# A change to a kernel

A Trainium2 kernel in raw Bass. Each change is traced through the code before it is run; then its result is given, and at the end why.

## The inputs

From the reference program:

~~~python
kernel_name = 'mk_adaln_d2_jaxref_r8_752cd1'
~~~

The reference program's inputs, by name, type and shape:

~~~text
L0_attn_x: float32 [4, 256, 256]
L0_attn_Wq: float32 [256, 2048]
L0_attn_Wk: float32 [256, 2048]
L0_attn_Wv: float32 [256, 2048]
L0_attn_Wz: float32 [256, 2048]
L0_attn_Wa: float32 [256, 16]
L0_attn_Wb: float32 [256, 16]
L0_attn_conv_q_w: float32 [2048, 4]
L0_attn_conv_k_w: float32 [2048, 4]
L0_attn_conv_v_w: float32 [2048, 4]
L0_attn_norm_w: float32 [2048]
L0_attn_Wout: float32 [2048, 256]
L0_ffn_lut: float32 [16]
L0_ffn_gate_idx: int32 [688, 256]
L0_ffn_up_idx: int32 [688, 256]
L0_ffn_down_idx: int32 [256, 688]
L0_c: float32 [4, 256]
L0_wmod: float32 [256, 1536]
L1_attn_wq_codes: float32 [256, 2048]
L1_attn_wq_scales: float32 [8, 2048]
L1_attn_bq: float32 [2048]
L1_attn_wk_codes: float32 [256, 2048]
L1_attn_wk_scales: float32 [8, 2048]
L1_attn_bk: float32 [2048]
L1_attn_wv_codes: float32 [256, 2048]
L1_attn_wv_scales: float32 [8, 2048]
L1_attn_bv: float32 [2048]
L1_attn_wo_codes: float32 [2048, 256]
L1_attn_wo_scales: float32 [64, 256]
L1_attn_bo: float32 [256]
L1_ffn_norm_w: float32 [256]
L1_ffn_gate_w: float32 [32, 256]
L1_ffn_w13: float32 [32, 256, 256]
L1_ffn_w2: float32 [32, 128, 256]
L1_ffn_shared_gate_w: float32 [256, 128]
L1_ffn_shared_up_w: float32 [256, 128]
L1_ffn_shared_down_w: float32 [128, 256]
L1_c: float32 [4, 256]
L1_wmod: float32 [256, 1536]
~~~

## The kernel

This version passes the check below. Parts that the changes do not touch are left out, as marked.

~~~python
from contextlib import ExitStack
import concourse.bass as bass
from concourse import mybir
ALU = mybir.AluOpType
ACT = mybir.ActivationFunctionType
AX = mybir.AxisListType
F32 = mybir.dt.float32
F32R = mybir.dt.float32r
I32 = mybir.dt.int32
U32 = mybir.dt.uint32
P = 128
B, S, D = 4, 256, 256
T = B * S
KC = D // P
NT = T // P
HN = NT // 2
H, HD, TAPS = 16, 128, 4
PAD = TAPS - 1
WIDE = P + TAPS
BAND = NT * WIDE
INTER, LUT = 688, 16
MT = -(-INTER // P)
UPC = KC * INTER
LUTC = 2 * UPC + MT * D
LW = LUTC // H
LPRE, LPOST = 2 * LW, 6 * LW
LC = 336
LCH = -(-LUTC // LC)
# ... lines 29 to 42 left out
assert sorted(LATE_NTH) == list(range(WRING + AHEAD, E))
assert LW * H == LUTC and HD == P
C_ID, C_ONE, C_INV, C_STRICT, C_MASK, C_SEAM, C_COS, C_SIN, C_IOTA, C_TOK = 0, 128, 256, 384, 512, 640, 643, 899, 1155, 1187
C_SEL = 1195
C_ALL = C_SEL + 4 * NT - 1
M_CW, M_NW, M_WBA, M_BQKV, M_BO, M_RMS, M_GW = 0, 192, 208, 272, 320, 322, 324
M_ALL = 324 + KC * E
REUSED = {"moe_T": "a0_q", "moe_x_hi": "a0_k", "moe_x_lo": "a0_v", "moe_ahead": "a0_w_hi", "moe_w_hi": "a0_ssq", "moe_w_lo": "a0_ssq_s", "moe_up_0": "a0_z", "moe_up_1": "a0_S", "moe_act": "a0_A",
# ... lines 51 to 57 stand in the diff
    ctx = ExitStack()
    slot_rows = nc.dram_tensor("slot_rows", (SLOTS, ROW), F32, kind="Internal").ap()
    out_rows = nc.dram_tensor("out_rows", (T * TOPK, D), F32, kind="Internal").ap()
    sq_rows = nc.dram_tensor("sq_rows", (P, T), F32, kind="Internal").ap()
    bands = nc.dram_tensor("bands", (2, P, BAND), F32, kind="Internal").ap()
    named = {}
    def sg(name):
        name = REUSED.get(name, name)
        if name not in named:
            named[name] = ctx.enter_context(nc.semaphore(name))
        return named[name]
    def norm(tag, step, k=KC - 1):
        order = [t for t in ("n0a", "n0b", "r0", "n1a", "n1b", "n2a", "n2b", "n3a", "n4a", "n3b", "n4b")
                 if t not in {"mean": "r0 n4a n4b", "centred": "r0 n4a n4b", "scaled": "r0 n4a n4b", "out": "r0 n4a n4b", "sq": "r0",
                              "var": "r0", "std": "n0a n0b r0 n1a n1b n2a n2b"}.get(step, "").split()]
        if step in ("centred", "sq", "scaled", "out"):
            return sg("norm_" + step), order.index(tag) * KC + k + 1
        return sg("norm_" + step), order.index(tag) + 1
    def at(name, n):
        return sg(name), n + (H if name in REUSED else 0)
# ... lines 78 to 87 left out
        return sg(f"moe_w{LATE_NTH[e] % WRING}"), 16 * (LATE_NTH[e] // WRING + 2)
    def rows_back(j, n):
        return loaded_last(f"moe_xb{2 * j + n}" if j < TOPK - 1 else f"moe_w{n}")
    def scattered(e):
        return [(sg(f"moe_sc{r}"), 32 * ((e - r) // RING + 1)) for r in range(RING)]
    def sb(name, cols, dt=F32):
        return ctx.enter_context(nc.sbuf_tensor(name, [P, cols], dt))[:, :]
    def twice(name, cols):
        with nc.sbuf_tensor(name, [P, cols], F32) as t:
            plain = t[:, :]
        return plain, sb(name + "_r", cols, F32R)
    with ctx:
        psum = ctx.enter_context(nc.psum_tensor("psum", [P, 8 * 512], F32))[:, :]
        def bank(i, n=512):
            return psum[:, i * 512:i * 512 + n]
        x_t, h_t = sb("x_t", KC * T), sb("h_t", KC * T)
        cst, par_in = sb("cst", C_ALL), sb("par_in", M_ALL)
        G, halves = twice("G", H * T + LUTC)
        lut_w, lut_w_r = G[:, H * T:H * T + LUTC], halves[:, H * T:H * T + LUTC]
        nowhere, nil = sb("nowhere", ROW), sb("nil", D)
        lut_idx = lut_w.bitcast(I32)
        ident, ones, inv_d = cst[:, C_ID:C_ID + P], cst[:, C_ONE:C_ONE + P], cst[:, C_INV:C_INV + P]
        strict = cst[:, C_STRICT:C_STRICT + P]
        half_scale, seam = 0.5 * SCALE, cst[:, C_SEAM:C_SEAM + PAD]
        cos_t, sin_t = cst[:, C_COS:C_COS + S], cst[:, C_SIN:C_SIN + S]
        iota_e, tok_id = cst[:, C_IOTA:C_IOTA + E], cst[:, C_TOK:C_TOK + NT]
        small = sb("small", 680)
        used = [0]
        def few(n):
            v = small[:, used[0]:used[0] + n]
            used[0] += n
            assert used[0] <= 640
            return v
        mod = [few(6 * KC * B), few(6 * KC * B)]
        msgn, mabs = few(6 * KC * B), few(6 * KC * B)
        stat, rstd, neg_half = few(NT), few(NT), few(2 * NT)
        ct = [few(KC * B), few(KC * B)]
# ... lines 125 to 127 left out
        lags = few(NT * TAPS)
        ga_bo = few(KC * B)
        eps5, eps6 = few(1), few(1)
        nmax, rsum, rinv = few(8), few(8), few(8)
        lut, lut_step = few(LUT), few(PAIRS)
        tok4 = few(NT)
        std, scale4, gate_rms = few(NT), few(NT), few(KC * E)
        ARENA = 24832
        arena, arena_r = twice("arena", ARENA)
        def carve(*sizes, base=0, of=arena):
            o, v = base, []
            for n in sizes:
                v.append(of[:, o:o + n])
                o += n
            assert o <= ARENA, o
            return v
        UW = B * (S + PAD)
        (uq, uk, uv, cq, ck, cv0, cv1, qr, kr, sqq, sqk, ze, A,
         gm0, gm1, v_tok, zo, gates, swq, swk, wh0, wh1, wz) = carve(
            UW, UW, UW, T, T, T, T, T + TAPS, T, T, T, T, BAND,
            BAND, BAND, T, T + T // 2, H * NT * TAPS, T, T, QKV, QKV, 2 * KC * P)
# ... lines 149 to 153 left out
        at_w = 3 * UW + 13 * T + T // 2 + TAPS + 3 * BAND + H * NT * TAPS
        wl0, wl1, wz_lo, w_hi0, w_hi1, wz_hi = carve(QKV, QKV, 2 * KC * P, QKV, QKV, 2 * KC * P, base=at_w, of=arena_r)
        w_lo, w_hi = [wl0, wl1], [w_hi0, w_hi1]
        wmod = [G[:, 0:KC * 6 * D], G[:, 4 * T:4 * T + KC * 6 * D]]
        ba_sb = G[0:2 * H, 6 * T:7 * T + PAD]
        n0_c, n0_sq, n0_d = [kr, sqk], [sqq, ze], [v_tok, A]
        ln_c, ln_sq, ln_b = carve(KC * T, KC * T, T)
        lv0, lv1, lb0, lb1 = carve((PAIRS - 1) * LC, (PAIRS - 1) * LC, LC, LC)
        lut_v, lut_b0 = [lv0, lv1], [lb0.bitcast(I32), lb1.bitcast(I32)]
        lut_bits = gm0[:, 0:3 * LC]
# ... lines 164 to 169 stand in the diff
        (qh0, qh1, ql0, ql1, k_h, k_l, vh0, vh1, vl0, vl1) = carve(*[T] * 10, of=arena_r)
        p0, p1 = carve(512, 512, base=10 * T)
        pt_h, pt_l = carve(4 * 512, 4 * 512, base=11 * T, of=arena_r)
        code, scl, w10, w11 = carve(QKV, QKV, QKV, QKV, base=15 * T)
        wqh0, wqh1, wql0, wql1 = carve(QK, QK, QK, QK, base=15 * T + 4 * QKV, of=arena_r)
        (wo_c,) = carve(H * D, base=15 * T + 4 * QKV + 4 * QK)
        wo_s = G[:, 12 * T:12 * T + H * D]
        hh_h, hh_l = lut_w_r[:, 0:KC * T], lut_w_r[:, KC * T:2 * KC * T]
        g_h, g_l = halves[:, 0:KC * T], halves[:, KC * T:2 * KC * T]
# ... lines 179 to 181 left out
        (xr, we0, we1, we2, we3) = carve(KC * T, EW, EW, EW, EW, base=5 * T)
        we = [we0, we1, we2, we3]
        moe_tiles = carve(*[2 * ROW] * RING, *[CAP] * 4, *[2 * D] * RING, T, D, base=10 * T)
# ... lines 185 to 188 left out
        w4, place = carve(NT * TOPK, 2 * E, base=at_x)
        e_halves = carve(*[2 * CAP] * 4, *[2 * D] * 4, base=at_x + NT * TOPK + 2 * E, of=arena_r)
        x_h, x_l, w_h, w_l = e_halves[0:2], e_halves[2:4], e_halves[4:6], e_halves[6:8]
        names = ("eq", "prod", "lg", "ex", "mk", "rank", "val", "far", "m8", "mi", "mif", "slot_f", "slot_i", "mx", "sm", "less", "nth")
        routes = carve(*[TOPK * HN * E, TOPK * HN * E, *[HN * E] * 6, HN * 8, HN * 8, HN * 8, HN * TOPK, HN * TOPK, HN, HN, HN * TOPK * TOPK, HN * TOPK] * 2,
                       E, NT * ROW, EW, base=10 * T)
        *routes, caps, xt, wsh = routes
        route = [dict(zip(names, routes[0:len(names)])), dict(zip(names, routes[len(names):]))]
        def carve_g(o, *sizes):
            v = []
            for n in sizes:
                v.append(G[:, o:o + n])
                o += n
            assert o <= H * T
# ... lines 203 to 209 left out
                return w_ahead[e - WRING]
            return we_of(before(e))
        def before(e):
            return e - 10 if e < 27 else e - 27
# ... lines 214 to 219 stand in the diff
            return v.rearrange("p (i t) -> p i t", t=n)
        def half(t, k, n):
            return t[:, k * T + n * 512:k * T + n * 512 + 512]
        def over_cols(v, n):
# ... lines 224 to 226 left out
        def modv(l, w, k, b):
            c = (w * KC + k) * B + b
# ... lines 229 to 239 left out
        def part(t, k):
            return t[:, k * 512:(k + 1) * 512]
        def part_mean_pe(pe, tag, n, at_bank):
            for k in range(KC):
                i = nc.tensor.matmul(bank(at_bank), inv_d, half(x_t, k, n), start=(k == 0), stop=(k == KC - 1))
# ... lines 245 to 255 left out
        def part_square_act(act, tag, c, sq):
            for k in range(KC):
                act.wait_ge(*norm(tag, "centred", k))
                nc.scalar.activation(part(sq, k), part(c, k), ACT.Square).then_inc(norm(tag, "sq")[0], 1)
        def part_centre_dve(dve, tag, n, c, at_bank=4):
            dve.wait_ge(*norm(tag, "mean"))
            for k in range(KC):
                nc.vector.tensor_tensor(part(c, k), half(x_t, k, n), bank(at_bank), ALU.subtract).then_inc(norm(tag, "centred")[0], 1)
# ... lines 264 to 267 left out
        def part_rstd_pool(pool, tag, n):
            pool.wait_ge(*norm(tag, "stat"))
            nc.gpsimd.tensor_tensor(rstd[:, n * HN:(n + 1) * HN], stat[:, n * HN:(n + 1) * HN], neg_half[:, 0:HN], ALU.pow)\
                .then_inc(norm(tag, "rstd")[0], 1)
# ... lines 272 to 275 left out
        def part_scale_dve(dve, tag, c_, at_bank=4):
            dve.wait_ge(*norm(tag, "spread"))
            for k in range(KC):
                nc.vector.tensor_tensor(part(c_, k), part(c_, k), bank(at_bank), ALU.mult).then_inc(norm(tag, "scaled")[0], 1)
# ... lines 280 to 306 left out
        def half_spread_pe(pe, tag, n):
            pe.wait_ge(*norm(tag, "diag"))
            nc.tensor.matmul(bank(4), ones, half(ln_b, 0, n), start=True, stop=True).then_inc(norm(tag, "spread")[0], 1)
        def half_square_act(act, tag, src, n, ready):
            for k in range(KC):
                act.wait_ge(*norm(*ready, k))
                nc.scalar.activation(half(ln_sq, k, n), half(src, k, n), ACT.Square).then_inc(norm(tag, "sq")[0], 1)
# ... lines 314 to 350 left out
        def ffn_bank(n, m, up):
            return bank((6, 7)[up] if (n, m) == (0, 1) else ((0, 3), (1, 2))[m % 2][up])
# ... lines 353 to 392 left out
        def _(sp):
# ... lines 394 to 416 left out
            def scatter(h, par):
                c = bass.ds(h * NT * TAPS, NT * TAPS)
                sp.dma_start(diagonals(par), by_tile(gates[:, c], TAPS)).then_inc(sg(f"a0_lags{par}"), 16)
# ... lines 420 to 456 left out
            sp.dma_start(lut_idx[:, LPRE:LUTC - LPOST].rearrange("p (h c) -> p h c", c=LW),
                         a["idx"].rearrange("h p c -> p h c")).then_inc(again("in_idx_b")[0], 16)
            sp.dma_start(wout[:, H * D // 2:H * D], a["w_out"][:, H * D // 2:H * D]).then_inc(sg("in_wout_b"), 16)
            sp.dma_start(lut_idx[:, LUTC - LPOST:LUTC], a["idx_post"]).then_inc(again("in_idx_c")[0], 16)
            sp.wait_ge(sg("a0_sq_rows"), 16 * H)
            sp.dma_start(sq_in, sq_rows).then_inc(again("in_sq")[0], 16)
            def load1(h):
                sp.dma_start(code, a["qkv_codes"][h]).then_inc(sg("a1_code"), 16)
# ... lines 465 to 474 stand in the diff
                    .then_inc(sg("in_wo"), 16)
            with sp.Fori(1, H) as h:
                sp.wait_ge(sg("a1_wmul"), h)
                load1(h)
# ... lines 479 to 482 left out
            sp.wait_ge(sg("attn_out"), 4 * KC)
# ... lines 484 to 493 left out
            def load_choice(j, parts=2):
                for wait in scattered(E - TOPK + j):
                    sp.wait_ge(*wait)
                for n in range(parts):
                    c = slice(n * NT // parts, (n + 1) * NT // parts)
# ... lines 499 to 522 left out
            for b in range(B):
                sp.wait_ge(sg("y_out"), KC * (b + 1))
                sp.dma_start(out.rearrange("p (k s) -> p k s", k=KC)[:, :, b * S:b * S + S],
                             x_t.rearrange("p (k s) -> p k s", k=KC)[:, :, b * S:b * S + S]).then_inc(sg("out_written"), 16)
            sp.wait_ge(sg("out_written"), 16 * B)
        @block.tensor
        def _(pe):
# ... lines 530 to 550 left out
            def by_halves(dst, w_h, w_l, x_h, x_l, start, stop):
                nc.tensor.matmul(dst, w_l, x_h, start=start, stop=False, skip_group_check=True)
                nc.tensor.matmul(dst, w_h, x_l, start=False, stop=False, skip_group_check=True)
                return nc.tensor.matmul(dst, w_h, x_h, start=False, stop=stop, skip_group_check=True)
# ... lines 555 to 575 left out
            def project_q(h, par):
# ... lines 577 to 579 left out
                if since(h, 2):
                    pe.wait_ge(sg("a0_v_tok"), h - 1)
# ... lines 582 to 591 left out
            def turn(h, hh, par, st, zq):
# ... lines 593 to 600 left out
                if 2 in st:
                    pe.wait_ge(sg("a0_sq_k"), h)
                    squared_sums(1, "k").then_inc(sg("a0_ssq"), 1)
                if 1 in st:
                    if since(h, 1):
                        pe.wait_ge(sg("a0_silu_z"), h)
                    if since(h, 2):
                        pe.wait_ge(sg("a0_on_lo"), h - 1)
# ... lines 609 to 616 left out
                if 3 in st:
# ... lines 618 to 620 left out
                    t.then_inc(sg("a0_gT"), 1)
# ... lines 622 to 659 left out
                if 1 in st:
                    pe.wait_ge(sg("a0_sq_q"), h + 1)
# ... lines 662 to 666 left out
                if 2 in st:
                    pe.wait_ge(sg("a0_A"), h)
                    pe.wait_ge(sg("a0_v_tok"), h)
                    pe.wait_ge(sg("a0_silu_z"), evens(h))
# ... lines 671 to 674 left out
                    for i in range(1, NT, 2):
                        c = (i - 1) * WIDE + P
                        m = nc.tensor.matmul(slot(1)[0:PAD, i * P:i * P + P], A[:, c:c + PAD], v_at[:, (i - 1) * P:i * P],
# ... lines 678 to 685 left out
            pe.wait_ge(sg("a0_v_tok"), H)
# ... lines 687 to 689 left out
            for m in range(KC):
                project_out(0, m, range(15, 16)).then_inc(sg("attn_out"), 1)
# ... lines 692 to 695 left out
            half_mean_pe(pe, "n1a", 0, 0)
            project_out(1, 0, range(5, 13))
            part_var_pe(pe, "n1a", fsq)
            project_out(1, 0, range(13, 16)).then_inc(sg("attn_out"), 1)
            project_out(1, 1, range(0, 4))
            part_spread_pe(pe, "n1a", fb)
# ... lines 702 to 723 stand in the diff
            pe.wait_ge(sg("lut_done"), -(-2 * UPC // LC))
            gate_up(0, 0)
            gate_up(0, 1)
            half_mean_pe(pe, "n1b", 1, 1)
            gate_up(0, 2)
            gate_up(0, 3)
            part_var_pe(pe, "n1b", fsq)
# ... lines 731 to 733 left out
            pe.wait_ge(*norm("n1b", "stat"))
            modulation(1, 5, range(6))
            part_spread_pe(pe, "n1b", fb)
            pe.wait_ge(sg("lut_done"), LCH)
            down(0)
            pe.wait_ge(*norm("n1b", "out"))
            gate_up(1, 0)
            gate_up(1, 1)
            half_mean_pe(pe, "n2a", 0, 2)
            gate_up(1, 2)
            gate_up(1, 3)
            part_var_pe(pe, "n2a", gsq)
            gate_up(1, 4)
            gate_up(1, 5)
            part_spread_pe(pe, "n2a", gb)
# ... lines 749 to 834 left out
            pe.wait_ge(sg("a1_womul"), 1)
# ... lines 836 to 887 left out
            for n in range(2):
                for m in range(KC):
                    for h in range(H):
# ... lines 891 to 893 left out
                        if h == H - 1:
                            i.then_inc(sg("attn_out"), 1)
# ... lines 896 to 975 left out
        def _(act):
# ... lines 977 to 981 left out
            def copy_ba():
                act.wait_ge(sg("ba_ps"), 1)
                nc.scalar.activation(ba_sb[:, 0:T], psum[0:2 * H, 4 * 512:4 * 512 + T], ACT.Copy).then_inc(sg("ba_sb"), 1)
# ... lines 985 to 987 left out
            def upper0(h, hh, par):
# ... lines 989 to 991 left out
                nc.scalar.activation(w_hi[par], wh[par][:, 0:QKV], ACT.Copy).then_inc(sg("a0_w_hi"), 1)
            def silu_and_tap(h, w, s, dst):
# ... lines 994 to 1006 left out
                nc.scalar.activation(by_batch(dst), by_batch(u[s])[:, :, 0:S], ACT.Copy,
                                     scale=par_in[:, bass.ds(M_CW + (w * H + h) * TAPS, 1)]).then_inc(sg("a0_tap_" + s), 1)
            def lut_act(c):
                o, n = lut_cols(c)
                act.wait_ge(sg("lut_b0"), c + 1)
                if c >= 2:
                    act.wait_ge(sg("lut_done"), c - 1)
                for p in range(1, PAIRS):
                    i = nc.scalar.activation(lut_v[c % 2][:, (p - 1) * LC:(p - 1) * LC + n], lut_b0[c % 2][:, 0:n], ACT.Identity,
                                             bias=lut[:, 2 * p:2 * p + 1], scale=lut_step[:, p:p + 1])
                i.then_inc(sg("lut_v"), 1)
                act.wait_ge(sg("lut_bits"), c + 1)
                nc.scalar.activation(lut_w[:, o:o + n], lut_b0[c % 2][:, 0:n], ACT.Identity, bias=lut[:, 0:1],
                                     scale=lut_step[:, 0:1]).then_inc(sg("lut_v0"), 1)
            def turn(h, hh, par, st, zq):
                if 3 in st:
                    act.wait_ge(sg("a0_o"), h - 1)
                    act.wait_ge(sg("a0_rqk"), h - 1)
                    for i in range(NT):
                        m = nc.scalar.activation(G[:, bass.ds((h - 2) * T + i * P, P)], slot(1)[:, i * P:i * P + P], ACT.Copy,
                                                 scale=rqk[par][:, i:i + 1])
                        if i == NT // 2 - 1:
                            m.then_inc(sg("a0_on_lo"), 1)
                    m.then_inc(sg("a0_on"), 1)
                    act.wait_ge(sg("a0_on"), h - 1)
                    if is_last(h, H + 1):
                        act.wait_ge(sg("a0_sq_rows"), 16 * (H - 1))
                    nc.scalar.activation(v_tok, G[:, bass.ds(h * T - KC * T, T)], ACT.Square).then_inc(sg("a0_sqo"), 1)
                if 4 in st:
                    upper0(h + 1, hh + par, 1 - par)
                if 1 in st:
                    if par == 0:
                        act.wait_ge(sg("a0_wz"), 32 * (hh + 1))
                        nc.scalar.activation(wz_hi, wz, ACT.Copy).then_inc(sg("a0_wz_hi"), 1)
# ... lines 1041 to 1045 left out
                if 3 in st:
                    act.wait_ge(sg("a0_gT"), h - 1)
# ... lines 1048 to 1057 left out
                if 1 in st:
# ... lines 1059 to 1062 left out
                    if since(h, 2):
                        act.wait_ge(sg("a0_gT"), h - 1)
# ... lines 1065 to 1067 left out
                    i.then_inc(sg("a0_silu_z"), 1)
                if is_last(h):
                    lut_act(0)
                if 2 in st:
                    act.wait_ge(sg("a0_vT"), h)
                    if since(h, 2) and not is_last(h):
                        act.wait_ge(sg("a0_sq_rows"), 16 * (h - 1))
                    act.wait_ge(sg("a0_rqk"), h)
                    for i in range(NT):
                        c = slice(i * P, i * P + P)
                        m = nc.scalar.activation((v_last if is_last(h) else v_tok)[:, c], slot(0)[:, c], ACT.Copy,
                                                 scale=rqk[1 - par][:, NT + i:NT + i + 1])
                    m.then_inc(sg("a0_v_tok"), 1)
                if is_last(h):
                    lut_act(1)
# ... lines 1083 to 1087 left out
            for n in range(2):
                for k in range(KC):
                    act.wait_ge(*norm(("n0a", "n0b")[n], "out", k))
                    nc.scalar.activation(half(hh_h, k, n), half(h_t, k, n), ACT.Copy).then_inc(sg("in_hi"), 1)
# ... lines 1092 to 1095 left out
            lut_act(3)
            lut_act(4)
            act.wait_ge(*norm("r0", "spread"))
            nc.scalar.activation(rb, psum[:, 4 * 512:4 * 512 + T], ACT.Copy).then_inc(sg("rms_sb"), 1)
# ... lines 1100 to 1107 stand in the diff
                if s >= 2:
                    act.wait_ge(sg("f_h"), s - 1)
                nc.scalar.activation(sgb[s % 2][0:r, :], ffn_bank(n, m, 0)[0:r, :], ACT.Silu).then_inc(sg("f_silu"), 1)
            def upper_in(n):
                for k in range(KC):
                    act.wait_ge(*norm(("n2a", "n2b")[n], "out", k))
                    nc.scalar.activation(half(g_h, k, n), half(h_t, k, n), ACT.Copy).then_inc(sg("in_hi"), 1)
# ... lines 1115 to 1133 stand in the diff
            upper_in(1)
            def turn1(h, hh, par, st):
                old = 1 - par
                def expo(b):
# ... lines 1138 to 1143 left out
                    for i in range(2):
                        e = nc.scalar.activation(prob[b % 2][:, i * S:i * S + S], bank(4 + b % 2)[:, i * S:i * S + S], ACT.Exp,
# ... lines 1146 to 1148 left out
                def pt_upper(b):
                    act.wait_ge(sg("a1_T"), 4 * (h - 1) + b + 1)
                    nc.scalar.activation(pt_h[:, b * 512:b * 512 + 512], bank(6 + b % 2), ACT.Copy).then_inc(sg("a1_pt_hi"), 1)
# ... lines 1152 to 1172 left out
                if 1 in st:
                    act.wait_ge(sg("a1_v"), h + 1)
                    nc.scalar.activation(v_h[par], slot(0) if since(h, 1) else slot(3), ACT.Copy).then_inc(sg("a1_hi"), 1)
# ... lines 1176 to 1191 left out
            def shared_silu(n):
                act.wait_ge(*at("moe_sh_up", 2 * n + 1))
                nc.scalar.activation(half(sgs, 0, n), bank(n), ACT.Silu).then_inc(sg("moe_sh_silu"), 1)
# ... lines 1195 to 1202 left out
            nc.scalar.activation(wov_t[0:E, :], psum[0:E, 6 * 512:6 * 512 + T], ACT.Copy).then_inc(sg("moe_wov_sb"), 1)
            def rows_e(e):
# ... lines 1205 to 1207 left out
                nc.scalar.activation(x_h[e % 2], bank(e % 2), ACT.Copy).then_inc(sg("moe_x_hi"), 1)
            def weights_e(e):
# ... lines 1210 to 1212 left out
                nc.scalar.activation(w_h[e % 2], we_of(e)[:, 0:2 * D], ACT.Copy).then_inc(sg("moe_w_hi"), 1)
# ... lines 1214 to 1223 left out
            for e in range(E):
# ... lines 1225 to 1229 left out
                if e % 2:
# ... lines 1231 to 1234 left out
                    nc.scalar.activation(eo[e % RING], bank(7), ACT.Copy).then_inc(sg("moe_eo_1"), 1)
# ... lines 1236 to 1239 left out
            for t in range(NT):
                o = t * TOPK * D
                act.wait_ge(*rows_back(0, t // HN))
                nc.scalar.activation(o4[:, o:o + D], o4[:, o:o + D], ACT.Copy, scale=w4[:, t * TOPK:t * TOPK + 1])\
                    .then_inc(sg("moe_scaled"), 1)
        @block.vector
        def _(dve):
            def modulation(l, at_bank, ws, ps, base):
# ... lines 1248 to 1251 left out
                dve.wait_ge(done, base + 1)
# ... lines 1253 to 1260 left out
                dve.wait_ge(done, base + 2)
                if GA in ws:
# ... lines 1263 to 1266 left out
                    dve.wait_ge(done, base + 3)
# ... lines 1268 to 1271 left out
                    dve.wait_ge(done, base + 4)
# ... lines 1273 to 1303 left out
            def gates_by_lag():
# ... lines 1305 to 1308 left out
                nc.vector.tensor_scalar(lags, ones[:, 0:NT * TAPS], half_scale, None, ALU.mult).then_inc(sg("a_sb"), 1)
# ... lines 1310 to 1336 left out
            def lut_dve(c):
# ... lines 1338 to 1340 left out
                if c:
                    dve.wait_ge(sg("lut_done"), c)
# ... lines 1343 to 1357 left out
                i.then_inc(sg("lut_done"), 1)
            def turn(h, hh, par, st, zq):
# ... lines 1360 to 1378 left out
                if 3 in st:
                    dve.wait_ge(sg("a0_on"), h - 1)
                    z = sz[1 - zq][par]
                    nc.vector.tensor_tensor(z, G[:, bass.ds((h - 2) * T, T)], z, ALU.mult).then_inc(sg("a0_g"), 1)
# ... lines 1383 to 1389 left out
                if is_last(h):
                    dve.wait_ge(sg("in_idx"), 32)
                    dve.wait_ge(sg("a0_rs_k"), H)
# ... lines 1393 to 1397 left out
                if 1 in st:
                    if par == 0:
                        dve.wait_ge(sg("a0_wz_hi"), hh + 1)
                        nc.vector.tensor_tensor(wz_lo, wz, wz_hi.bitcast(F32), ALU.subtract).then_inc(sg("a0_wz_lo"), 1)
# ... lines 1402 to 1408 left out
                if 2 in st:
# ... lines 1410 to 1413 left out
                    half = 6 * WIDE
# ... lines 1415 to 1427 left out
            def attn_half(n):
                dve.wait_ge(sg("rms_sb"), 1)
                for k in range(KC):
                    dve.wait_ge(sg("attn_out"), KC * n + k + 1)
                    nc.vector.tensor_tensor(part(fc, k), out_bank(n, k), rb[:, n * 512:n * 512 + 512], ALU.mult).then_inc(sg("y"), 1)
                dve.wait_ge(sg("y"), KC * (n + 1))
                residual_half(dve, n, GA, lambda k: part(fc, k))
                dve.wait_ge(sg("x_new"), KC * (n + 1))
            def ffn_half(n):
                for k in range(KC):
                    dve.wait_ge(sg("f_down"), KC * n + k + 1)
                residual_half(dve, n, GB, lambda k: bank(6 + k))
                dve.wait_ge(sg("x_new"), KC * (n + 3))
            def product_f(n, m):
                r, s = min(P, INTER - m * P), n * MT + m
                dve.wait_ge(sg("f_u"), s + 1)
                dve.wait_ge(sg("f_silu"), s + 1)
                nc.vector.tensor_tensor(hsb[0:r, m * 512:m * 512 + 512], ffn_bank(n, m, 1)[0:r, :], sgb[s % 2][0:r, :], ALU.mult)\
                    .then_inc(sg("f_h"), 1)
            def lower_in(n):
                for k in range(KC):
# ... lines 1449 to 1454 stand in the diff
            dve.wait_ge(sg("rms_sum"), 1)
            nc.vector.tensor_scalar(stat, stat, 1.0 / (H * HD), 1e-6, ALU.mult, ALU.add).then_inc(norm("r0", "stat")[0], 1)
            lut_dve(3)
# ... lines 1458 to 1462 left out
            part_centre_dve(dve, "n1a", 0, fc)
            lut_dve(6)
            part_stat_dve(dve, "n1a", 0)
            lut_dve(7)
            part_diag_dve(dve, "n1a", 0, fb)
# ... lines 1468 to 1498 stand in the diff
            part_centre_dve(dve, "n2b", 1, gc)
            part_stat_dve(dve, "n2b", 1)
            part_diag_dve(dve, "n2b", 1, gb)
            part_modulate_dve(dve, "n2b", 1, 1, gc, SA, CA)
            lower_in(1)
            def turn1(h, hh, par, st):
                old = 1 - par
                def peak(b):
# ... lines 1507 to 1509 left out
                    nc.vector.tensor_reduce(m, by_tile(bank(4 + b % 2), S), AX.X, ALU.max).then_inc(sg("a1_max"), 1)
                    dve.wait_ge(sg("a1_max"), n + 1)
                    nc.vector.tensor_scalar(m, m, -SCALE, None, ALU.mult).then_inc(sg("a1_nmax"), 1)
                def normed(b):
# ... lines 1514 to 1517 left out
                    for i in range(2):
                        p = prob[b % 2][:, i * S:i * S + S]
                        m = nc.vector.tensor_scalar(p, p, rinv[:, 2 * b + i:2 * b + i + 1], None, ALU.mult)
                    m.then_inc(sg("a1_norm"), 1)
                def lower(n, dst, src, upper, bias=None):
                    dve.wait_ge(sg("a1_hi"), 3 * h + n)
                    if bias is None:
# ... lines 1525 to 1584 left out
            def normed_half(n):
                for k in range(KC):
                    dve.wait_ge(sg("attn_out"), 2 * KC + KC * n + k + 1)
# ... lines 1588 to 1594 left out
            def scaled_half(n):
                dve.wait_ge(*at("moe_xt_ps", 2 * n + 2))
                half_diag_dve(dve, ("n4a", "n4b")[n], n, scale4)
                for k in range(KC):
                    nc.vector.tensor_tensor(half(xr, k, n), half(xr, k, n), bank(4), ALU.mult).then_inc(sg("xrn"), 1)
            def chosen_half(n):
# ... lines 1601 to 1629 left out
                nc.vector.tensor_tensor(by_tile(xt.bitcast(I32), ROW)[:, n * HN:(n + 1) * HN, D:ROW], by_tile(r["rank"], E),
                                        over_cols(tok4[:, n * HN:(n + 1) * HN], E), ALU.add).then_inc(sg("moe_dst"), 1)
                dve.wait_ge(*at("moe_dst", n + 1))
# ... lines 1633 to 1660 left out
            def shared_half(n):
                dve.wait_ge(*at("moe_sh_up", 2 * n + 2))
                dve.wait_ge(*at("moe_sh_silu", n + 1))
                nc.vector.tensor_tensor(half(aas, 0, n), bank(2 + n), half(sgs, 0, n), ALU.mult).then_inc(sg("moe_sh_act"), 1)
            def added_half(n):
                for k in range(KC):
                    dve.wait_ge(*at("moe_sh_down", 2 * n + k + 1))
                    nc.vector.tensor_tensor(half(y0, k, n), bank(2 * k + n), half(h_t, k, n), ALU.add).then_inc(sg("moe_y0"), 1)
# ... lines 1669 to 1682 left out
            def rows_e(e):
# ... lines 1684 to 1686 left out
                nc.vector.tensor_tensor(x_l[e % 2], bank(e % 2), x_h[e % 2].bitcast(F32), ALU.subtract).then_inc(sg("moe_x_lo"), 1)
# ... lines 1688 to 1728 left out
            def choice_added(j, t):
                rows = o4[:, t * TOPK * D:(t + 1) * TOPK * D]
                dve.wait_ge(*rows_back(j, t // HN))
                if j == 1:
                    dve.wait_ge(*at("moe_scaled", t + 1))
# ... lines 1734 to 1753 left out
        def _(pool):
# ... lines 1755 to 1758 left out
            nc.gpsimd.memset(ba_sb[:, T:T + PAD], 0.0).then_inc(sg("ba_sb"), 1)
# ... lines 1760 to 1762 left out
            nc.gpsimd.memset(qr[:, T:T + TAPS], 0.0).then_inc(sg("pool_set"), 1)
# ... lines 1764 to 1767 left out
            def turn(h, hh, par, st):
                if 3 in st:
                    pool.wait_ge(sg("a0_sqo"), h - 1)
                    if since(h, 3):
                        pool.wait_ge(sg("a0_sq_rows"), 16 * (h - 2))
                    nc.gpsimd.dma_start(sq_rows, v_tok, accum_op=ALU.add).then_inc(sg("a0_sq_rows"), 16)
# ... lines 1774 to 1778 left out
                if 1 in st:
                    for s in "qk":
                        pool.wait_ge(sg("a0_rc_" + s), h + 1)
                        pool.wait_ge(sg("a0_rs_" + s), h + 1)
                        for to, of in ((0, 64), (64, 0)):
                            nc.gpsimd.dma_start(rot[s][to:to + 64, :], sw[s][of:of + 64, :], accum_op=ALU.add)\
# ... lines 1785 to 1788 left out
            part_rstd_pool(pool, "n1a", 0)
            def weights(h, par):
                pool.wait_ge(sg("a1_code"), 80 * (h + 1))
                if since(h, 2):
                    pool.wait_ge(sg("a1_v"), h - 1)
                nc.gpsimd.tensor_tensor(w1[par], code, scl, ALU.mult).then_inc(sg("a1_wmul"), 1)
            def weights_lower(h, par):
# ... lines 1796 to 1810 stand in the diff
                    weights_lower(2 * i + par, par)
            pool.wait_ge(*at("moe_fill", 2 * 16 * H))
            for t in range(NT):
                n, r = t // HN, route[t // HN]
                pool.wait_ge(*at("moe_dst", n + 1))
# ... lines 1816 to 1897 left out
~~~

## The check

Each version is built for the chip and then run in the instruction-level simulator with its race detector on. The run must end, and the outputs must be finite and agree with the reference within bounds. A version can fail by a data race, a semaphore race, a deadlock, NaN or inf, wrong values, a read of memory that it has not written, or a refusal by the build. The simulator fills memory that was never written with NaN and refuses most reads of bytes that still belong to an earlier tile.

## Change 1, to the kernel above

~~~diff
--- before.py
+++ after.py
@@ -51,7 +51,8 @@
           "moe_silu": "a0_o", "moe_eo_0": "a0_g", "moe_eo_1": "a0_gT", "moe_down": "a0_vT", "moe_xt": "a0_v_tok",
           "moe_sh_up": "a0_rc_k", "moe_mask": "a0_rc_q", "moe_count": "a0_rqk", "moe_sum": "a0_tap_k", "moe_xt_ps": "a0_gT_sb",
           "moe_sh_down": "a0_sqo", "moe_y0": "a0_silu_q", "moe_wov": "a0_silu_k", "moe_slot": "a0_silu_v",
-          "moe_dst": "a0_silu_z", "moe_scaled": "a0_sq_q"}
+          "moe_dst": "a0_silu_z", "f_w_hi": "a0_tap_q", "f_w_lo": "a0_rs_q", "f_x_hi": "a0_rs_k", "f_x_lo": "a0_on_lo",
+          "f_h_hi": "a0_sq_k", "f_h_lo": "a0_v_tok", "moe_scaled": "a0_sq_q"}
 AGAIN = {"in_idx_b": ("in_x", 32), "in_idx_c": ("in_c", 48), "in_wout_a": ("in_wmod0", 32), "in_wmod1": ("in_wout_b", 32),
          "in_sq": ("in_wmod0b", 32)}
 def build(nc, a, out, b_rows, code_rows):
@@ -164,6 +165,14 @@
         (hsb,) = carve(MT * 512, base=3 * UW + 3 * T)
         v_last, sgb, fc, fsq, fb = sqq, [sqq[:, 0:512], sqq[:, 512:1024]], sqk, ze, A[:, 0:T]
         rb, sq_in = swq, swk
+        up_at = 3 * UW + 9 * T + TAPS + 3 * BAND
+        (wg_h,) = carve(2 * UPC, base=up_at, of=arena_r)
+        wd_h, wd_l = halves[:, 10 * T + 512:12 * T], lut_w_r[:, 2 * UPC:LUTC]
+        xf = [[halves[:, 0:T], halves[:, T:2 * T]], carve(T, T, base=at_w, of=arena_r)]
+        hsb_h = [*carve(512, 512, 512, 512, base=at_w + 2 * T, of=arena_r), halves[:, 7 * T:7 * T + 512], halves[:, 7 * T + 512:8 * T]]
+        (hsb_l,) = carve(MT * 512, base=3 * UW + 3 * T, of=arena_r)
+        in_full = (0, 1)
+        split_order = [m for m in range(MT) if m not in in_full] + list(in_full)
         (wout,) = carve(H * D, base=at_w)
         gc, gsq, gb = G[:, 8 * T:9 * T], G[:, 9 * T:10 * T], G[:, 10 * T:10 * T + 512]
         QK = 2 * KC * P
@@ -214,6 +223,13 @@
         (diag3,) = carve_g(EW, T)
         def chunk(t, k):
             return t[:, k * T:(k + 1) * T]
+        def f_w_hi_at(m):
+            return split_order.index(m) + 1 + (2 if m in in_full else 0)
+        def up_tile(t, m):
+            r = min(P, INTER - m * P)
+            return t[:, 0:2 * UPC].rearrange("p (j c) -> p j c", c=INTER)[:, :, m * P:m * P + r]
+        def down_part(t, j):
+            return t[:, j * MT * P:(j + 1) * MT * P]
         def by_batch(v):
             return v.rearrange("p (b s) -> p b s", b=B)
         def by_tile(v, n=P):
@@ -465,10 +481,11 @@
                 for g in range(4):
                     sp.dma_start(scl[32 * g:32 * g + 32, :], a["qkv_scales"][h][g:g + 1, :].broadcast_to([32, QKV]))\
                         .then_inc(sg("a1_code"), 16)
-            sp.wait_ge(sg("a0_gT"), H)
-            load1(0)
             sp.wait_ge(sg("attn_out"), 2 * KC)
             sp.dma_start(wmod[1], a["wmod1"]).then_inc(again("in_wmod1")[0], 16)
+            sp.wait_ge(sg("f_u"), 2 * MT)
+            load1(0)
+            sp.wait_ge(sg("f_down"), 2 * KC)
             sp.dma_start(wo_c, a["wo_codes"]).then_inc(sg("in_wo"), 16)
             for g in range(4):
                 sp.dma_start(wo_s[32 * g:32 * g + 32, :], a["wo_scales"][g:g + 1, :].broadcast_to([32, H * D]))\
@@ -702,22 +719,33 @@
             project_out(1, 1, range(4, 16)).then_inc(sg("attn_out"), 1)
             def gate_up(n, m):
                 r, s = min(P, INTER - m * P), n * MT + m
-                if s >= 2:
+                full = n == 0 and m in in_full
+                if s >= 2 and s != 3:
                     pe.wait_ge(sg("f_h"), s - 1)
+                if not full:
+                    pe.wait_ge(*at("f_x_lo", KC * (n + 1)))
+                    pe.wait_ge(*at("f_w_lo", f_w_hi_at(m)))
                 for up in range(2):
                     if s == 3:
                         pe.wait_ge(sg("y"), KC + up + 1)
                     for k in range(KC):
-                        i = nc.tensor.matmul(ffn_bank(n, m, up)[0:r, :], lut_w[:, up * UPC + k * INTER + m * P:up * UPC + k * INTER + m * P + r],
-                                             half(h_t, k, n), start=(k == 0), stop=(k == KC - 1))
+                        w = slice(up * UPC + k * INTER + m * P, up * UPC + k * INTER + m * P + r)
+                        if full:
+                            i = nc.tensor.matmul(ffn_bank(n, m, up)[0:r, :], lut_w[:, w], half(h_t, k, n),
+                                                 start=(k == 0), stop=(k == KC - 1))
+                        else:
+                            i = by_halves(ffn_bank(n, m, up)[0:r, :], wg_h[:, w], lut_w_r[:, w], part(xf[n][0], k), part(xf[n][1], k),
+                                          k == 0, k == KC - 1)
                     i.then_inc(sg(("f_g", "f_u")[up]), 1)
             def down(n):
+                pe.wait_ge(*at("f_w_lo", MT - len(in_full) + 2))
                 for m in range(MT):
                     r = min(P, INTER - m * P)
-                    pe.wait_ge(sg("f_h"), n * MT + m + 1)
+                    pe.wait_ge(*at("f_h_lo", n * MT + m + 1))
                     for o in range(KC):
-                        i = nc.tensor.matmul(bank(6 + o), lut_w[0:r, 2 * UPC + m * D + o * P:2 * UPC + m * D + o * P + P],
-                                             hsb[0:r, m * 512:m * 512 + 512], start=(m == 0), stop=(m == MT - 1))
+                        c = slice(m * D + o * P, m * D + o * P + P)
+                        i = by_halves(bank(6 + o), wd_h[0:r, c], wd_l[0:r, c], hsb_h[m][0:r, :], hsb_l[0:r, m * 512:m * 512 + 512],
+                                      m == 0, m == MT - 1)
                         if m == MT - 1:
                             i.then_inc(sg("f_down"), 1)
             pe.wait_ge(*norm("n1a", "out"))
@@ -1100,8 +1128,28 @@
             lut_act(5)
             lut_act(6)
             part_square_act(act, "n1a", fc, fsq)
-            for c in range(7, 11):
-                lut_act(c)
+            lut_act(7)
+            lut_act(8)
+            lut_act(9)
+            def upper_x(n):
+                for k in range(KC):
+                    act.wait_ge(*norm(("n1a", "n1b")[n], "out", k))
+                    nc.scalar.activation(part(xf[n][0], k), half(h_t, k, n), ACT.Copy).then_inc(sg("f_x_hi"), 1)
+            def upper_gate_up(m):
+                act.wait_ge(sg("lut_done"), -(-2 * UPC // LC))
+                act.wait_ge(sg("a0_sq_rows"), 16 * H)
+                nc.scalar.activation(up_tile(wg_h, m), up_tile(lut_w, m), ACT.Copy).then_inc(sg("f_w_hi"), 1)
+            def upper_down():
+                act.wait_ge(sg("lut_done"), LCH)
+                act.wait_ge(sg("attn_out"), 2 * KC)
+                for j in range(2):
+                    nc.scalar.activation(down_part(wd_h, j), down_part(lut_w[:, 2 * UPC:LUTC], j), ACT.Copy).then_inc(sg("f_w_hi"), 1)
+            def upper_h(n, m):
+                r = min(P, INTER - m * P)
+                act.wait_ge(sg("f_h"), n * MT + m + 1)
+                nc.scalar.activation(hsb_h[m][0:r, :], hsb[0:r, m * 512:m * 512 + 512], ACT.Copy).then_inc(sg("f_h_hi"), 1)
+            upper_x(0)
+            lut_act(10)
             def silu_f(n, m):
                 r, s = min(P, INTER - m * P), n * MT + m
                 act.wait_ge(sg("f_g"), s + 1)
@@ -1115,19 +1163,39 @@
             def upper_w1(h, par):
                 act.wait_ge(sg("a1_wmul"), h + 1)
                 nc.scalar.activation(w1_h[par], w1[par][:, 0:QK], ACT.Copy).then_inc(sg("a1_w_hi"), 1)
+            upper_gate_up(2)
+            upper_gate_up(3)
             silu_f(0, 0)
             lut_act(11)
+            upper_gate_up(4)
             silu_f(0, 1)
+            upper_h(0, 0)
+            upper_gate_up(5)
             lut_act(12)
             silu_f(0, 2)
+            upper_h(0, 1)
             part_square_act(act, "n1b", fc, fsq)
-            for m in range(3, MT):
-                silu_f(0, m)
-            for m in range(0, 3):
-                silu_f(1, m)
+            silu_f(0, 3)
+            upper_h(0, 2)
+            silu_f(0, 4)
+            upper_h(0, 3)
+            upper_down()
+            silu_f(0, 5)
+            upper_h(0, 4)
+            upper_h(0, 5)
+            upper_gate_up(0)
+            upper_gate_up(1)
+            upper_x(1)
+            silu_f(1, 0)
+            silu_f(1, 1)
+            upper_h(1, 0)
+            silu_f(1, 2)
+            upper_h(1, 1)
             part_square_act(act, "n2a", gc, gsq)
             for m in range(3, MT):
                 silu_f(1, m)
+                upper_h(1, m - 1)
+            upper_h(1, MT - 1)
             upper_w1(0, 0)
             upper_in(0)
             part_square_act(act, "n2b", gc, gsq)
@@ -1449,6 +1517,27 @@
                     dve.wait_ge(sg("in_hi"), KC * (n + 2) + k + 1)
                     nc.vector.tensor_tensor(half(g_l, k, n), half(h_t, k, n), half(g_h, k, n).bitcast(F32), ALU.subtract)\
                         .then_inc(sg("in_lo"), 1)
+            def lower_x(n):
+                for k in range(KC):
+                    dve.wait_ge(*at("f_x_hi", KC * n + k + 1))
+                    nc.vector.tensor_tensor(part(xf[n][1], k), half(h_t, k, n), part(xf[n][0], k).bitcast(F32), ALU.subtract)\
+                        .then_inc(sg("f_x_lo"), 1)
+            def lower_gate_up(m):
+                dve.wait_ge(*at("f_w_hi", f_w_hi_at(m)))
+                if m in in_full:
+                    dve.wait_ge(sg("f_u"), m + 1)
+                nc.vector.tensor_tensor(up_tile(lut_w_r, m), up_tile(lut_w_r, m).bitcast(F32), up_tile(wg_h, m).bitcast(F32), ALU.subtract)\
+                    .then_inc(sg("f_w_lo"), 1)
+            def lower_down():
+                for j in range(2):
+                    dve.wait_ge(*at("f_w_hi", MT - len(in_full) + j + 1))
+                    nc.vector.tensor_tensor(down_part(wd_l, j), down_part(wd_l, j).bitcast(F32), down_part(wd_h, j).bitcast(F32),
+                                            ALU.subtract).then_inc(sg("f_w_lo"), 1)
+            def lower_h(n, m):
+                r, c = min(P, INTER - m * P), slice(m * 512, m * 512 + 512)
+                dve.wait_ge(*at("f_h_hi", n * MT + m + 1))
+                nc.vector.tensor_tensor(hsb_l[0:r, c], hsb_l[0:r, c].bitcast(F32), hsb_h[m][0:r, :].bitcast(F32), ALU.subtract)\
+                    .then_inc(sg("f_h_lo"), 1)
             lut_dve(2)
             dve.wait_ge(*again("in_sq"))
             nc.vector.tensor_reduce(stat, by_tile(sq_in), AX.X, ALU.add).then_inc(sg("rms_sum"), 1)
@@ -1468,31 +1557,52 @@
             lut_dve(8)
             part_modulate_dve(dve, "n1a", 0, 0, fc, SB_, CB)
             lut_dve(9)
+            lower_x(0)
             lut_dve(10)
+            lower_gate_up(2)
             attn_half(1)
+            lower_gate_up(3)
             product_f(0, 0)
             lut_dve(11)
             product_f(0, 1)
+            lower_h(0, 0)
+            lower_gate_up(4)
             part_centre_dve(dve, "n1b", 1, fc)
+            product_f(0, 2)
+            lower_gate_up(5)
+            lower_h(0, 1)
             lut_dve(12)
-            product_f(0, 2)
             product_f(0, 3)
+            lower_h(0, 2)
             part_stat_dve(dve, "n1b", 1)
             product_f(0, 4)
             part_diag_dve(dve, "n1b", 1, fb)
+            lower_h(0, 3)
+            lower_down()
             product_f(0, 5)
+            lower_h(0, 4)
+            lower_h(0, 5)
             part_modulate_dve(dve, "n1b", 1, 0, fc, SB_, CB)
+            lower_gate_up(0)
+            lower_x(1)
+            lower_gate_up(1)
             modulation(1, 5, range(6), 3, 6)
             ffn_half(0)
             product_f(1, 0)
             product_f(1, 1)
+            lower_h(1, 0)
             part_centre_dve(dve, "n2a", 0, gc)
             product_f(1, 2)
+            lower_h(1, 1)
             product_f(1, 3)
+            lower_h(1, 2)
             part_stat_dve(dve, "n2a", 0)
             product_f(1, 4)
             part_diag_dve(dve, "n2a", 0, gb)
+            lower_h(1, 3)
             product_f(1, 5)
+            lower_h(1, 4)
+            lower_h(1, 5)
             part_modulate_dve(dve, "n2a", 0, 1, gc, SA, CA)
             lower_in(0)
             ffn_half(1)
@@ -1796,15 +1906,15 @@
                 pool.wait_ge(sg("a1_w_hi"), h + 1)
                 nc.gpsimd.tensor_tensor(w1_l[par], w1[par][:, 0:QK], w1_h[par].bitcast(F32), ALU.subtract)\
                     .then_inc(sg("a1_w_lo"), 1)
+            part_rstd_pool(pool, "n1b", 1)
+            part_rstd_pool(pool, "n2a", 0)
             weights(0, 0)
-            part_rstd_pool(pool, "n1b", 1)
-            pool.wait_ge(sg("in_wo"), 80)
-            nc.gpsimd.tensor_tensor(wo_c, wo_c, wo_s, ALU.mult).then_inc(sg("a1_womul"), 1)
-            part_rstd_pool(pool, "n2a", 0)
             weights_lower(0, 0)
             part_rstd_pool(pool, "n2b", 1)
             weights(1, 1)
             weights_lower(1, 1)
+            pool.wait_ge(sg("in_wo"), 80)
+            nc.gpsimd.tensor_tensor(wo_c, wo_c, wo_s, ALU.mult).then_inc(sg("a1_womul"), 1)
             with pool.Fori(1, H // 2) as i:
                 for par in range(2):
                     weights(2 * i + par, par)
~~~

### Trace

1. Diff, hunk by hunk.
 - REUSED: six new names, f_w_hi→a0_tap_q, f_w_lo→a0_rs_q, f_x_hi→a0_rs_k, f_x_lo→a0_on_lo, f_h_hi→a0_sq_k, f_h_lo→a0_v_tok.
 - Buffers: wg_h, wd_h, wd_l, xf, hsb_h, hsb_l; index helpers f_w_hi_at, up_tile, down_part.
 - SP: load1(0) now waits f_u 12; wo_c/wo_s loads wait f_down 4.
 - PE: gate_up and down use split operands, except gate_up(0,0) and (0,1); the f_h wait at s=3 is dropped.
 - ACT: upper_x, upper_gate_up, upper_down, upper_h, interleaved with lut_act and silu_f.
 - DVE: the lower_* helpers, interleaved; product_f(0,2) moves ahead of lut_dve(12).
 - Pool: the rstd steps go first and the wo multiply goes later.

2. Arena columns. UW=1036, T=1024, BAND=1056. v_tok starts at 3108+9216+4+3168=15496, which is up_at. wg_h takes 2752 columns, 15496..18248, over v_tok, zo and the first 192 columns of gates. v_tok is read by the accumulating DMA into sq_rows; `act.wait_ge(sg("a0_sq_rows"), 16 * H)` closes that. code/scl/w10/w11 start at 15360 and overlap wg_h; load1(0) now waits f_u 2*MT=12, after every gate_up matmul. That closes the load side.

3. xf[0] is G columns 0..2T, heads 0 and 1. Can project_out still read them? PE issues `project_out(1, 1, range(0, 4))` before `part_spread_pe(pe, "n1a", fb)`, and upper_x(0) waits for n1a "out", which follows the spread. The Trainium skill's tensor engine page states that matmuls complete in program order, so heads 0..3 have been read. Closed.

4. wout is 20616..24712. xf[1] is 20616..22664 and hsb_h[0..3] is 22664..24712, inside ARENA 24832. Does upper_h(0,0) overwrite wout early? It waits f_h 1; product_f(0,0) follows attn_half(1), which waits attn_out 4. Closed. hsb_h[4..5] lie at 7T..8T, beside wmod[1] at 4T..7T, and follow upper_down's `act.wait_ge(sg("attn_out"), 2 * KC)`. wd_h is 10752..12288, just after gb's end at 10752.

5. Weight counts. split_order=[2,3,4,5,0,1]. f_w_hi_at gives 1,2,3,4 for m=2..5 and 7,8 for m=0,1. ACT issues 2,3,4,5, down twice, then 0,1, and DVE lowers in that order. down waits 6. The first full tiles are protected by `dve.wait_ge(sg("f_u"), m + 1)`. The counts agree.

6. PSUM. s=2 uses banks 0,3 and waits f_h 1. s=1 used banks 6,7, so s=3 on banks 1,2 has no earlier FFN tenant; the y waits 3 and 4 remain. s=4 waits f_h 3 and s=5 waits f_h 4. down(0) on banks 6,7 waits f_w_lo 6, which DVE issues after product_f(0,1). Dropping the s=3 wait is harmless here.

7. hsb in place: product_f writes it, ACT reads it after f_h, and lower_h waits f_h_hi at n*MT+m+1. product_f(1,0) follows ffn_half(0), which waits f_down 2, so down(0) has finished with hsb_l and hsb_h. Closed.

8. Lock-step of ACT and DVE, early part. lut_act(9) waits lut_done 8, supplied by lut_dve(7). upper_x(0) then feeds lower_x(0), after lut_dve(9). lut_act(10) feeds lut_dve(10). upper_gate_up(2) needs lut_done 9, which lut_dve(8) gives. silu_f(0,0) feeds product_f(0,0); lut_act(11) feeds lut_dve(11); silu_f(0,1) feeds product_f(0,1); upper_h(0,0) feeds lower_h(0,0). Every pair named here stands in the same order on both engines.

9. Lock-step at chunk 12. ACT now runs `upper_gate_up(5)`, `lut_act(12)`, `silu_f(0, 2)`. DVE runs part_centre_dve n1b, `product_f(0, 2)`, `lower_gate_up(5)`, `lower_h(0, 1)`, `lut_dve(12)`. product_f(0,2) has s=2 and `dve.wait_ge(sg("f_silu"), s + 1)`, so it needs f_silu 3, from silu_f(0,2). That stands behind lut_act(12) in ACT's FIFO. lut_act(12) contains `act.wait_ge(sg("lut_bits"), c + 1)`, that is 13, as well as lut_b0 13 and lut_done 11. lut_done 11 comes from lut_dve(10). Who raises lut_bits to 13?

10. The increment of lut_bits is in left-out lines. The printed lines still bear on it. lut_bits is one buffer, gm0[:, 0:3*LC], while lut_b0 and lut_v are doubled. lut_dve(c) has `if c: dve.wait_ge(sg("lut_done"), c)`, a wait on its own previous chunk. Such a wait fits DVE rewriting the single bit buffer that the previous chunk's selects read. ACT's lut_bits wait stands just before it overwrites lut_w[:, o:o+n], the same bytes as lut_idx, so the bits must be taken from the indices first. This points to chunk c's bits being made inside lut_dve(c).

11. With that producer the cycle is: DVE stands in product_f(0,2) waiting f_silu 3; ACT stands in lut_act(12) waiting lut_bits 13; lut_bits 13 needs lut_dve(12), three calls later on DVE. Before the change lut_dve(12) preceded product_f(0,2), so ACT could get through. No timing lets either engine pass. If the bits were made a chunk ahead or by another engine, this cycle would vanish.

12. Semaphore reuse. f_h_lo maps to a0_v_tok, but the dictionary still has `"moe_xt": "a0_v_tok"`. sg gives both names one semaphore and at() adds only H=16. lower_h adds 12, so it stands at 28 before the MoE part. A wait at("moe_xt", n) with n up to 12 would pass at once on the FFN's increments. The moe_xt producer and waiters are left out; if they carry the order for xt, its readers run early and a data race follows. The other five targets clash with no listed name, and each has one increment per head by symmetry or by a printed wait.

13. Pool: weights(0,0) waits a1_code 80, after f_u 12. Both rstd steps for n1b and n2a now stand before it, so FFN half 1 is not blocked by the load. The wo multiply waits in_wo 80, after f_down 4, and stands behind part_rstd n2b, whose inputs do not need wo. No cycle here.

14. Weighing. The new order around lut_dve(12) is met first and, with the producer the printed waits suggest, stops every schedule. The doubled use of a0_v_tok is met only in the MoE part and would give a data race if the run got that far. Buffer placement and split counts hold. The forecast is a hang at chunk 12, with the shared semaphore as second candidate.

Verdict before the run: it deadlocks (chance of passing: 8 in 100).

### Result

The version read memory that it had not written, or went out of bounds.

~~~text
RuntimeError: Attempt to read data for sbuf tensor G_r (id: 11) accessed memory that's potentially conflicting with
  - G (line 97, 
~~~

## Trying a fix

The message refuses a read through `G_r` (id 11) because its bytes conflict with `G`, allocated at line 97 in `twice`; the rest is cut and names no instruction. Table lookup writes `lut_w`, a view of `G`. The new `lower_gate_up(2)` is the likely first reader: it takes those weights as `up_tile(lut_w_r, m).bitcast(F32)`, before anything wrote them through `G_r`. `lower_down` repeats this, and `lower_h` reads `hsb_l` where `product_f` wrote `hsb`. A repair must read through the plain name and write through the rounded one, as `wz_lo` does; the in-place layout stays.

Two hidden faults need mending: steps 9 to 11 (lut_bits 13, likely from `lut_dve(12)`) and step 12 (`f_h_lo` shares `moe_xt`'s semaphore). Unused `a0_on` also counts 16.

~~~diff
--- before.py
+++ after.py
@@ -53,5 +53,5 @@
           "moe_sh_down": "a0_sqo", "moe_y0": "a0_silu_q", "moe_wov": "a0_silu_k", "moe_slot": "a0_silu_v",
           "moe_dst": "a0_silu_z", "f_w_hi": "a0_tap_q", "f_w_lo": "a0_rs_q", "f_x_hi": "a0_rs_k", "f_x_lo": "a0_on_lo",
-          "f_h_hi": "a0_sq_k", "f_h_lo": "a0_v_tok", "moe_scaled": "a0_sq_q"}
+          "f_h_hi": "a0_sq_k", "f_h_lo": "a0_on", "moe_scaled": "a0_sq_q"}
 AGAIN = {"in_idx_b": ("in_x", 32), "in_idx_c": ("in_c", 48), "in_wout_a": ("in_wmod0", 32), "in_wmod1": ("in_wout_b", 32),
          "in_sq": ("in_wmod0b", 32)}
@@ -1527,15 +1527,15 @@
                 if m in in_full:
                     dve.wait_ge(sg("f_u"), m + 1)
-                nc.vector.tensor_tensor(up_tile(lut_w_r, m), up_tile(lut_w_r, m).bitcast(F32), up_tile(wg_h, m).bitcast(F32), ALU.subtract)\
+                nc.vector.tensor_tensor(up_tile(lut_w_r, m), up_tile(lut_w, m), up_tile(wg_h, m).bitcast(F32), ALU.subtract)\
                     .then_inc(sg("f_w_lo"), 1)
             def lower_down():
                 for j in range(2):
                     dve.wait_ge(*at("f_w_hi", MT - len(in_full) + j + 1))
-                    nc.vector.tensor_tensor(down_part(wd_l, j), down_part(wd_l, j).bitcast(F32), down_part(wd_h, j).bitcast(F32),
+                    nc.vector.tensor_tensor(down_part(wd_l, j), down_part(lut_w[:, 2 * UPC:LUTC], j), down_part(wd_h, j).bitcast(F32),
                                             ALU.subtract).then_inc(sg("f_w_lo"), 1)
             def lower_h(n, m):
                 r, c = min(P, INTER - m * P), slice(m * 512, m * 512 + 512)
                 dve.wait_ge(*at("f_h_hi", n * MT + m + 1))
-                nc.vector.tensor_tensor(hsb_l[0:r, c], hsb_l[0:r, c].bitcast(F32), hsb_h[m][0:r, :].bitcast(F32), ALU.subtract)\
+                nc.vector.tensor_tensor(hsb_l[0:r, c], hsb[0:r, c], hsb_h[m][0:r, :].bitcast(F32), ALU.subtract)\
                     .then_inc(sg("f_h_lo"), 1)
             lut_dve(2)
@@ -1569,8 +1569,8 @@
             lower_gate_up(4)
             part_centre_dve(dve, "n1b", 1, fc)
+            lut_dve(12)
             product_f(0, 2)
             lower_gate_up(5)
             lower_h(0, 1)
-            lut_dve(12)
             product_f(0, 3)
             lower_h(0, 2)
~~~

In the three patched helpers the lowered operand is now read under the name that last wrote it and rewritten at the same address for the matmuls. `lut_dve(12)` again precedes `product_f(0, 2)`, matching ACT, and its own waits do not need that product. `f_h_lo` counts 17 to 28 on `a0_on`, after DVE has waited for 16 there. The remaining risk is a left-out use of `a0_on`, or a reuse of arena or G columns that the first fault hid. Chance of passing: 74 in 100.

The patched version was refused by the build.

~~~text
DOES NOT COMPILE: (TensorTensor: I-6597)Source Kernel "kernel:"File "kernel.py",line 1529 [INTERNAL_ERROR] [NCC_IBIR228] State buffer allocation failed: total size of tensors that need to be allocated in state buffer to execute I-6597 exceeds state buffer per-partition capacity.
Total accessed bytes per partition: 264712
Tensor details:
G: 82688 Bytes per Partition and total of: 10584064 Bytes in SB
arena_r: 99328 Bytes per Partition and total of: 12713984 Bytes in SB
G_r: 82688 Bytes per Partition and total of: 10584064 Bytes in SB
SB partition size: 229376
[cut]
~~~

### A second try, on top of the first

The first patch fell short: the build refuses it, so the run tells nothing about its other lines. Line 1529, counted in the patched file, is `lower_gate_up`'s subtraction. It now touches `G` (82688 bytes), `G_r` (82688) and `arena_r` (99328), together 264704 of the reported 264712, above 229376. The verifier sums whole tensors, although `G` and `G_r` share bytes. `lower_h` has the same slip for m=4 and 5, whose `hsb_h` lies in `G_r`: 2 * 99328 + 82688 = 281344. `lower_down` needs only `G` and `G_r`, 165376. The repair tried here keeps both names without a third tensor in one instruction. Each of the two helpers therefore subtracts in place under the plain name, waits, then rounds it into the `F32R` name. Two increments per tile change the counts.

~~~diff
--- before.py
+++ after.py
@@ -226,4 +226,6 @@
         def f_w_hi_at(m):
             return split_order.index(m) + 1 + (2 if m in in_full else 0)
+        def f_w_lo_at(m):
+            return f_w_hi_at(m) + split_order.index(m) + 1
         def up_tile(t, m):
             r = min(P, INTER - m * P)
@@ -725,5 +727,5 @@
                 if not full:
                     pe.wait_ge(*at("f_x_lo", KC * (n + 1)))
-                    pe.wait_ge(*at("f_w_lo", f_w_hi_at(m)))
+                    pe.wait_ge(*at("f_w_lo", f_w_lo_at(m)))
                 for up in range(2):
                     if s == 3:
@@ -739,8 +741,8 @@
                     i.then_inc(sg(("f_g", "f_u")[up]), 1)
             def down(n):
-                pe.wait_ge(*at("f_w_lo", MT - len(in_full) + 2))
+                pe.wait_ge(*at("f_w_lo", 2 * (MT - len(in_full)) + 2))
                 for m in range(MT):
                     r = min(P, INTER - m * P)
-                    pe.wait_ge(*at("f_h_lo", n * MT + m + 1))
+                    pe.wait_ge(*at("f_h_lo", 2 * (n * MT + m + 1)))
                     for o in range(KC):
                         c = slice(m * D + o * P, m * D + o * P + P)
@@ -1527,6 +1529,8 @@
                 if m in in_full:
                     dve.wait_ge(sg("f_u"), m + 1)
-                nc.vector.tensor_tensor(up_tile(lut_w_r, m), up_tile(lut_w, m), up_tile(wg_h, m).bitcast(F32), ALU.subtract)\
+                nc.vector.tensor_tensor(up_tile(lut_w, m), up_tile(lut_w, m), up_tile(wg_h, m).bitcast(F32), ALU.subtract)\
                     .then_inc(sg("f_w_lo"), 1)
+                dve.wait_ge(*at("f_w_lo", f_w_lo_at(m) - 1))
+                nc.vector.tensor_scalar(up_tile(lut_w_r, m), up_tile(lut_w, m), 1.0, None, ALU.mult).then_inc(sg("f_w_lo"), 1)
             def lower_down():
                 for j in range(2):
@@ -1537,6 +1541,8 @@
                 r, c = min(P, INTER - m * P), slice(m * 512, m * 512 + 512)
                 dve.wait_ge(*at("f_h_hi", n * MT + m + 1))
-                nc.vector.tensor_tensor(hsb_l[0:r, c], hsb[0:r, c], hsb_h[m][0:r, :].bitcast(F32), ALU.subtract)\
+                nc.vector.tensor_tensor(hsb[0:r, c], hsb[0:r, c], hsb_h[m][0:r, :].bitcast(F32), ALU.subtract)\
                     .then_inc(sg("f_h_lo"), 1)
+                dve.wait_ge(*at("f_h_lo", 2 * (n * MT + m) + 1))
+                nc.vector.tensor_scalar(hsb_l[0:r, c], hsb[0:r, c], 1.0, None, ALU.mult).then_inc(sg("f_h_lo"), 1)
             lut_dve(2)
             dve.wait_ge(*again("in_sq"))
~~~

The largest pair, `arena` with `arena_r`, totals 198656 bytes, below 229376. Weight counts become 2, 4, 6, 8 for tiles 2 to 5, 10 after `lower_down`, and 12 and 14 for tiles 0 and 1; activation counts end at 24. PE waits only for the rounded copies, and each new DVE wait names its own preceding increment. Risks are the build's view of the rounding operation and any placement or semaphore fault that neither run has reached. Chance of passing: 70 in 100.

The patched version passed the check.

The patched version passes, not run on a chip. The name faults are cured and the totals fit. Try 1 errs in "before anything wrote them through `G_r`": `hh_h` and `hh_l` had, before the lookup. `a0_on` is "Unused" only in REUSED. The chunk-12 order rests on left-out lines; neither it nor `a0_on` was tested alone. Given up: `product_f(0, 2)` ahead of `lut_dve(12)`, and one-operation lowering in two helpers. To keep that order, `lut_act(12)` would have to follow both `silu_f(0, 2)` and `upper_h(0, 1)`, since `lower_h(0, 1)` also stood ahead of `lut_dve(12)`.

## Why change 1 failed

`twice` allocates `G`, leaves its `with`, then puts `G_r` on the same bytes. The rule, from the message and the check's wording, is that most reads under one tensor name of bytes last written under the other are refused. Before the change, no printed subtraction read its own output's bytes through the rounded name: `wz_lo` is taken from `wz`, and `lower_in` from `h_t`. `bitcast` changes the dtype, not the tensor.

The second rule comes from the build. The tensors that one instruction touches are summed whole, once per name, against the partition size, even where two names lie on the same bytes. So the plain source, the rounded output and an upper part in a third large tensor do not fit one subtraction. Subtracting under the plain name and then rounding keeps each instruction within the limit.

For the name fault only the checker objects. By the code, both names address the same bytes, and `f_w_hi` orders the read after the upper copy, which itself waits for `lut_done`. The chip was not run.

The trace in hindsight. Step 7 went wrong: it covered `hsb` "in place" and closed on semaphore order alone. Step 5 counted the weight semaphores and closed the full tiles without asking under which name `lower_gate_up` reads. Both assumed that a float32r view with `.bitcast(F32)` is the plain tensor. The printed `twice`, with its early exit from `with`, and the pair `lut_w` / `lut_w_r` showed two tensors. No step added up the tensors of one instruction either, which decides how the read may be mended.

Steps 9 to 11 forecast a hang at chunk 12. It was not reached: `lower_gate_up(2)` comes before `product_f(0, 2)`. The patched version puts `lut_dve(12)` back ahead of that product, so the hang stays likely but not run. Step 12's sharing of `a0_v_tok` is real in the printed dictionary, and the patched version moves `f_h_lo` to `a0_on`; the effect of the sharing is also not run. Step 14 therefore ranked a later fault first.

To carry over. When a change makes an operation read or rewrite bytes over which two tensors are laid, check for each input that the last writer used the same tensor name; a `bitcast` does not return to the other tensor, and semaphore order does not answer the question. Then add up the whole tensors that the instruction names, since the build counts both names of the shared bytes.
